# A change to a kernel

A Trainium2 kernel in Tile. Each change is traced through the code before it is run; then its result is given, and at the end why.

## The inputs

The reference program's inputs, by name, type and shape:

~~~text
x: float32 [8, 112, 256]
ctx_512: float32 [8, 375, 128]
L0_attn_Wih_q: float32 [1024, 256]
L0_attn_Whh_q: float32 [1024, 256]
L0_attn_b_q: float32 [1024]
L0_attn_Wih_k: float32 [1024, 256]
L0_attn_Whh_k: float32 [1024, 256]
L0_attn_b_k: float32 [1024]
L0_attn_Wq1: float32 [64, 256]
L0_attn_bq1: float32 [64]
L0_attn_Wq2: float32 [1024, 64]
L0_attn_bq2: float32 [1024]
L0_attn_Wk1: float32 [64, 256]
L0_attn_bk1: float32 [64]
L0_attn_Wk2: float32 [256, 64]
L0_attn_bk2: float32 [256]
L0_attn_Wv: float32 [256, 256]
L0_attn_bv: float32 [256]
L0_attn_Wo: float32 [256, 1024]
L0_xattn_Wq: float32 [256, 256]
L0_xattn_bq: float32 [256]
L0_xattn_Wk: float32 [128, 256]
L0_xattn_bk: float32 [256]
L0_xattn_Wv: float32 [128, 256]
L0_xattn_bv: float32 [256]
L0_ffn_w_gate: int32 [768, 256]
L0_ffn_w_up: int32 [768, 256]
L0_ffn_w_down: int32 [256, 768]
L1_attn_Wq: float32 [256, 256]
L1_attn_bq: float32 [256]
L1_attn_Wk: float32 [256, 256]
L1_attn_bk: float32 [256]
L1_attn_Wv: float32 [256, 256]
L1_attn_bv: float32 [256]
L1_attn_Wo: float32 [256, 256]
L1_attn_bo: float32 [256]
L1_xattn_Wq: float32 [256, 256]
L1_xattn_bq: float32 [256]
L1_xattn_Wk: float32 [128, 256]
L1_xattn_bk: float32 [256]
L1_xattn_Wv: float32 [128, 256]
L1_xattn_bv: float32 [256]
L1_xattn_Wo: float32 [256, 256]
L1_xattn_bo: float32 [256]
L1_ffn_gate_w: float32 [9, 256]
L1_ffn_dyn_gate_w: float32 [8, 128, 256]
L1_ffn_dyn_up_w: float32 [8, 128, 256]
L1_ffn_dyn_down_w: float32 [8, 256, 128]
L1_ffn_sh_gate_w: float32 [1, 512, 256]
L1_ffn_sh_up_w: float32 [1, 512, 256]
L1_ffn_sh_down_w: float32 [1, 256, 512]
L2_attn_Wq: float32 [256, 1024]
L2_attn_Wk: float32 [256, 512]
L2_attn_Wv: float32 [256, 512]
L2_attn_Wo: float32 [1024, 256]
L2_xattn_ln1_g: float32 [256]
L2_xattn_ln1_b: float32 [256]
L2_xattn_ln2_g: float32 [256]
L2_xattn_ln2_b: float32 [256]
L2_xattn_a1_wq: float32 [16, 256, 32]
L2_xattn_a1_wk: float32 [16, 256, 32]
L2_xattn_a1_wv: float32 [16, 256, 32]
L2_xattn_a1_li1_w: float32 [512, 256]
L2_xattn_a1_li1_b: float32 [256]
L2_xattn_a1_lnx_g: float32 [256]
L2_xattn_a1_lnx_b: float32 [256]
L2_xattn_a1_lny_g: float32 [256]
L2_xattn_a1_lny_b: float32 [256]
L2_xattn_a1_ln3_g: float32 [256]
L2_xattn_a1_ln3_b: float32 [256]
L2_xattn_a1_li2_w: float32 [256, 1024]
L2_xattn_a1_li2_b: float32 [1024]
L2_xattn_a1_li3_w: float32 [1024, 256]
L2_xattn_a1_li3_b: float32 [256]
L2_xattn_a2_wq: float32 [16, 256, 32]
L2_xattn_a2_wk: float32 [16, 128, 32]
L2_xattn_a2_wv: float32 [16, 128, 32]
L2_xattn_a2_li1_w: float32 [512, 256]
L2_xattn_a2_li1_b: float32 [256]
L2_xattn_a2_lnx_g: float32 [256]
L2_xattn_a2_lnx_b: float32 [256]
L2_xattn_a2_lny_g: float32 [128]
L2_xattn_a2_lny_b: float32 [128]
L2_xattn_a2_ln3_g: float32 [256]
L2_xattn_a2_ln3_b: float32 [256]
L2_xattn_a2_li2_w: float32 [256, 1024]
L2_xattn_a2_li2_b: float32 [1024]
L2_xattn_a2_li3_w: float32 [1024, 256]
L2_xattn_a2_li3_b: float32 [256]
L2_ffn_w1_w: float32 [1024, 256]
L2_ffn_w1_s: float32 [1024]
L2_ffn_w2_w: float32 [1024, 256]
L2_ffn_w2_s: float32 [1024]
L2_ffn_h1_w: float32 [1024, 1024]
L2_ffn_h1_s: float32 [1024]
L2_ffn_h2_w: float32 [1024, 1024]
L2_ffn_h2_s: float32 [1024]
L2_ffn_w3_w: float32 [256, 1024]
L2_ffn_w3_s: float32 [256]
L3_attn_Wp: float32 [256, 40]
L3_attn_bp: float32 [40]
L3_attn_Wv: float32 [256, 256]
L3_attn_Wo: float32 [256, 256]
L3_xattn_Wq: float32 [256, 256]
L3_xattn_Wkv: float32 [512, 128]
L3_xattn_Wo: float32 [256, 256]
L3_ffn_gate_w: float32 [1024, 256]
L3_ffn_up_w: float32 [1024, 256]
L3_ffn_down_w: float32 [256, 1024]
L3_ffn_s_in: float32 [1]
L3_ffn_s_in_down: float32 [1]
~~~

## The kernel

This version passes the check below. Parts that the changes do not touch are left out, as marked.

~~~python
from contextlib import ExitStack
import numpy as np
import concourse.bass as bass
import concourse.tile as tile
from concourse import bass_isa, mybir
from concourse._compat import with_exitstack
F32 = mybir.dt.float32
I32 = mybir.dt.int32
BF16 = mybir.dt.bfloat16
AF = mybir.ActivationFunctionType
ALU = mybir.AluOpType
AX = mybir.AxisListType
ET = mybir.EngineType
PSUM = bass.MemoryType.PSUM
P = 128
S, NB, D = 112, 8, 256
T = S * NB
HT = T // 2
HB = NB // 2
CTX, CH, NCH, DC = 375, 125, 3, 128
# ... lines 21 to 24 left out
TINY = 1.1754944e-38
def _fm(w):
    k, n = w.shape
    return w.reshape(k // P, P, n).transpose(1, 0, 2).reshape(P, -1)
def _col(v):
    return v.reshape(-1, P).T
def _row(v):
    return np.broadcast_to(v[None, :], (P, v.shape[0]))
def _spread(w, hd=16, to=32):
    k = w.shape[0]
# ... lines 35 to 40 stand in the diff
    return np.moveaxis(a, 2, 0).reshape(1024, *w.shape[1:])
def _pairs(w):
    rest = w.shape[1:]
    return w.reshape(2, 2, 4, 64, *rest).swapaxes(1, 2).reshape(1024, *rest)
def _paths(w):
    k = w.shape[0]
    out = np.zeros((k, 8, 32), w.dtype)
    out[:, :, :10] = np.repeat(w.reshape(k, 8, 5), 2, axis=2)
    return out.reshape(k, 256)
def _down(w):
    return w.transpose(0, 2, 1).reshape(-1, D)
def _weights(inp):
# ... lines 53 to 55 left out
    blobs = [
        [("l0a_ih_q", _fm(_gates(a("Wih_q")).T))],
        [("l0a_hh_q", _fm(_gates(a("Whh_q")).T))],
        [("l0a_ih_k", _fm(_gates(a("Wih_k")).T))],
        [("l0a_hh_k", _fm(_gates(a("Whh_k")).T))],
        [("l0a_b_q", _row(_gates(a("b_q")))), ("l0a_b_k", _row(_gates(a("b_k"))))],
        [
            ("l0a_wq2", _pairs(a("Wq2")).T),
            ("l0a_wk2", a("Wk2").T),
            ("l0a_wq1", _fm(a("Wq1").T)),
            ("l0a_wk1", _fm(a("Wk1").T)),
            ("l0a_bv", _row(a("bv"))),
        ],
        [
            ("l0a_wv", _fm(a("Wv").T)),
            ("l0x_wq", _fm(xa("Wq"))),
            ("l0x_wk", xa("Wk")),
            ("l0x_wv", xa("Wv")),
            ("l0x_bv", _row(xa("bv"))),
        ],
        [("l0a_wo", _fm(a("Wo").T))],
    ]
    ints = [_fm(f("w_gate").T), _fm(f("w_up").T), _fm(f("w_down").T)]
    v0 = [
        ("l0a_bq1", a("bq1")[:, None]),
        ("l0a_bk1", a("bk1")[:, None]),
        ("l0a_bq2", _col(_pairs(a("bq2")))),
        ("l0a_bk2", _col(a("bk2"))),
        ("l0x_bq", _col(xa("bq"))),
        ("l0x_bk", _col(xa("bk"))),
    ]
    a, xa, f = g("L1_attn"), g("L1_xattn"), g("L1_ffn")
    gate = np.concatenate([f("dyn_gate_w").reshape(-1, D), f("sh_gate_w").reshape(-1, D)]).T
    up = np.concatenate([f("dyn_up_w").reshape(-1, D), f("sh_up_w").reshape(-1, D)]).T
    down = np.concatenate([_down(f("dyn_down_w")), _down(f("sh_down_w"))])
    blobs += [
# ... lines 92 to 98 stand in the diff
        [
            ("l1x_wq", _fm(_spread(xa("Wq")))),
            ("l1x_wk", _spread(xa("Wk"))),
            ("l1x_wv", xa("Wv")),
            ("l1x_bv", _row(xa("bv"))),
        ],
        [
            ("l1x_wo", _fm(_spread(xa("Wo").T).T)),
            ("l1x_bo", _row(xa("bo"))),
            ("l1f_router", _fm(f("gate_w").T)),
        ],
    ]
    for j in range(3):
        cols = slice(512 * j, 512 * j + 512)
        blobs.append([(f"l1f_gate{j}", _fm(gate[:, cols])), (f"l1f_up{j}", _fm(up[:, cols]))])
    for j in range(2):
# ... lines 115 to 121 stand in the diff
    a, xa, f = g("L2_attn"), g("L2_xattn"), g("L2_ffn")
    def heads(w):
        return w.transpose(1, 0, 2).reshape(w.shape[1], -1)
    blobs += [
        [("l2a_wq", _fm(a("Wq")))],
        [("l2a_wk", _fm(a("Wk"))), ("l2a_wv", _fm(a("Wv")))],
        [("l2a_wo", _fm(a("Wo")))],
        [
            ("l2x_ln1_g", _row(xa("ln1_g"))),
            ("l2x_ln1_b", _row(xa("ln1_b"))),
            ("a1_li1_b", _row(xa("a1_li1_b"))),
            ("a1_li3_b", _row(xa("a1_li3_b"))),
        ],
        [("a1_wq", _fm(heads(xa("a1_wq")))), ("a1_wk", _fm(heads(xa("a1_wk"))))],
        [("a1_wv", _fm(heads(xa("a1_wv")))), ("a1_li1", _fm(xa("a1_li1_w")))],
        [("a1_li2", _fm(xa("a1_li2_w")))],
        [("a1_li3", _fm(xa("a1_li3_w")))],
        [
            ("a2_wq", _fm(heads(xa("a2_wq")))),
# ... lines 141 to 143 left out
        [
            ("a2_li1", _fm(xa("a2_li1_w"))),
# ... lines 146 to 150 left out
        [("a2_li2", _fm(xa("a2_li2_w")))],
        [("a2_li3", _fm(xa("a2_li3_w")))],
# ... lines 153 to 165 left out
    blobs += [
        [
            ("l3a_wp", _fm(_paths(a("Wp")))),
            ("l3a_wv", _fm(a("Wv"))),
            ("l3a_wo", _fm(a("Wo"))),
        ],
        [
            ("l3x_wq", _fm(_spread(xa("Wq").T))),
            ("l3x_wk", _spread(wkv[:, :D])),
            ("l3x_wv", wkv[:, D:]),
            ("l2f_w3_s", _row(inp["L2_ffn_w3_s"])),
        ],
        [("l3x_wo", _fm(_spread(xa("Wo")).T))],
    ]
    raw = [_fm(f("gate_w")), _fm(f("up_w")), _fm(f("down_w"))]
    v3 = [
        ("l3a_bp", _col(_paths(a("bp")[None])[0])),
# ... lines 183 to 186 left out
def _constants():
    f32 = np.float32
    i = np.arange(S)
    le = (i[:, None] <= i[None, :]).astype(f32)
    d = i[:, None] - i[None, :]
    k = np.where(np.abs(d) <= 3, np.exp(-(d.astype(f32) ** 2) / f32(2.0 * 0.4**2)), 0).astype(f32)
    local = k / (k.sum(axis=-1, keepdims=True) + f32(1e-10))
    inv = (1.0 / 10000.0 ** (np.arange(0, 128, 2, dtype=f32) / f32(128))).astype(f32)
    ang = np.outer(inv, i.astype(f32)).astype(f32)
    cos, sin = np.cos(ang), np.sin(ang)
    row = np.arange(P) % 32
    depth = ((row // 2)[:, None] == np.arange(5)[None, :]) & (row < 10)[:, None]
    used = row < 10
# ... lines 200 to 205 stand in the diff
        ("le", le),
        ("gt", 1 - le),
        ("localT", f32(1.0 - 0.6) * local.T),
        ("cos", np.concatenate([cos, cos])),
# ... lines 210 to 215 stand in the diff
        ("p_off", np.where(used, row % 2, 0).astype(f32)[:, None]),
    ]
def _lay(parts, cols=None):
    at, where = 0, {}
    width = cols or sum(a.shape[1] for _, a in parts)
    out = np.zeros((P, width), np.float32)
    for name, a in parts:
        assert a.dtype == np.float32, name
        out[: a.shape[0], at : at + a.shape[1]] = a
        where[name] = (at, *a.shape)
        at += a.shape[1]
    assert at <= width
    return out, where, at
def _pack(inp):
    blobs, ints, raw, vec = _weights(inp)
    laid = [_lay(b, COLS) for b in blobs]
    where = {n: (i, *w) for i, (_, ws, _) in enumerate(laid) for n, w in ws.items()}
# ... lines 233 to 245 left out
class _Ring:
    def __init__(self, nc, pool, src, where, used):
        self.nc, self.pool, self.src, self.where, self.used = nc, pool, src, where, used
        self.tiles, self.dead = [], 0
# ... lines 250 to 260 left out
    def __call__(self, name, k=None):
        i, at, rows, cols = self.where[name]
# ... lines 263 to 265 left out
class _Kernel:
    def __init__(self, ctx, tc, args, plan):
# ... lines 268 to 271 left out
        self.small = ctx.enter_context(tc.tile_pool(name="small", bufs=4))
        ring = ctx.enter_context(tc.tile_pool(name="ring", bufs=NBUF))
# ... lines 274 to 285 left out
        self.xn = pool.tile([P, NB, D], F32, tag="xn", name="xn")
        self.xnT = pool.tile([P, 2, T], F32, tag="xnT", name="xnT")
        self.ident = self.c("ident")
    def c(self, name):
        at, rows, cols = self.cw[name]
        return self.cst[:rows, at : at + cols]
    def v(self, name, i=0):
        at, rows, _ = self.vw[name]
        return self.vec[:rows, at + i : at + i + 1]
    def t(self, pool, shape, tag, dt=F32):
        self.n += 1
        return pool.tile(shape, dt, tag=tag, name=f"{tag}_{self.n}")
    def cp(self, out, in_):
        self.turn ^= 1
        if self.turn:
            self.nc.vector.tensor_copy(out, in_)
        else:
            self.nc.scalar.copy(out, in_)
    def mm(self, out, pairs):
        for i, (lhsT, rhs) in enumerate(pairs):
            self.nc.tensor.matmul(out, lhsT, rhs, start=i == 0, stop=i == len(pairs) - 1)
    def stats(self, src, rows, n, g=None):
        nc, small = self.nc, self.small
        st = self.t(small, [P, 24, 6], "st")
        mv = self.t(small, [P, 24, 2], "mv")
        va = self.t(small, [P, 24], "va")
        sd = self.t(small, [P, 24], "sd")
        rs = self.t(small, [P, 24], "rs")
        t = self.t(small, [P, 24], "nt")
        for i in range(n):
            nc.vector.bn_stats(st[:rows, i, :], src[:rows, i, :])
# ... lines 317 to 320 left out
        nc.vector.reciprocal(rs, sd)
        nc.vector.tensor_tensor(t, rs, rs, ALU.mult)
        nc.vector.tensor_tensor(t, t, va, ALU.mult)
        nc.vector.tensor_scalar(t, t, -0.5, 1.5, ALU.mult, ALU.add)
        nc.vector.tensor_tensor(rs, rs, t, ALU.mult)
        return mv, rs
    def normalise(self, src, dst, rows=S, n=NB):
        mv, rs = self.stats(src, rows, n)
        for i in range(n):
            self.nc.vector.tensor_scalar(
# ... lines 331 to 348 stand in the diff
                src[:S, half * HB + j, kc * P : (kc + 1) * P],
                self.ident[:S, :S],
            )
        return tp[:, :HT]
    def tokens(self, b, src=None):
        src = self.xnT if src is None else src
        return [src[:, k, b * S : (b + 1) * S] for k in range(src.shape[1])]
    def add_to_x(self, b, ps, row=None):
        nc = self.nc
        if row is not None:
            nc.gpsimd.tensor_tensor(self.x[:S, b, :], self.x[:S, b, :], row[:S, :], ALU.add)
        nc.vector.tensor_tensor(self.x[:S, b, :], ps, self.x[:S, b, :], ALU.add)
    def softmax_rows(self, sc, work, heads, scale, mask=None):
        nc = self.nc
        e = self.t(work, [P, 4, S], "e")[:S, :heads, :]
        mx = self.t(self.small, [P, 4], "mx")[:S, :heads]
        src = sc
        if mask is not None:
            nc.vector.tensor_tensor(e, sc, mask[:, None, :].to_broadcast([S, heads, S]), ALU.add)
            src = e
        nc.vector.tensor_reduce(mx, src, AX.X, ALU.max)
        nc.vector.tensor_tensor(e, src, mx[:, :, None].to_broadcast([S, heads, S]), ALU.subtract)
        nc.scalar.activation(e, e, AF.Exp, scale=scale)
        return e
    def heads_T(self, e, work, ps, heads, mask=None):
        nc = self.nc
        tp = self.t(ps, [P, 512], "tr")
        for j in range(heads):
            nc.tensor.transpose(tp[:S, j * S : (j + 1) * S], e[:, j, :], self.ident[:S, :S])
        eT = self.t(work, [P, 4, S], "eT")[:S, :heads, :]
        src = tp[:S, : heads * S].rearrange("p (h s) -> p h s", h=heads)
        if mask is None:
            self.cp(eT, src)
        else:
            nc.vector.tensor_tensor(eT, src, mask[:, None, :].to_broadcast([S, heads, S]), ALU.mult)
        return eT
    def scores(self, ps, qk):
        sc = self.t(ps, [P, 512], "sc")
        for j, (q, k) in enumerate(qk):
            self.mm(sc[:S, j * S : (j + 1) * S], [(q, k)])
        return sc[:S, : len(qk) * S].rearrange("p (h t) -> p h t", h=len(qk))
    def out_T(self, o, work, ps, cols):
        n = cols // P
        oT = self.t(work, [P, n, S], "oT")
        for c0 in range(0, n, 4):
            m = min(4, n - c0)
            tp = self.t(ps, [P, 512], "tr")
            for j in range(m):
                c = c0 + j
                self.nc.tensor.transpose(
                    tp[:, j * S : (j + 1) * S], o[:S, c * P : (c + 1) * P], self.ident[:S, :S]
                )
            self.cp(oT[:, c0 : c0 + m, :], tp[:, : m * S].rearrange("p (c s) -> p c s", c=m))
        return [oT[:, c, :] for c in range(n)]
    def project(self, ps, b, o_T, wo):
        out = self.t(ps, [P, 512], "mm")[:S, :D]
        self.mm(out, [(o, wo[:, c, :]) for c, o in enumerate(o_T)])
        return out
    def self_psum(self, ctx):
        return ctx.enter_context(self.tc.tile_pool(name="ps_self", bufs=2, space=PSUM))
    def l0_attn(self):
        nc, tc, w = self.nc, self.tc, self.w
        with ExitStack() as outer:
            keep = outer.enter_context(tc.tile_pool(name="l0a", bufs=1))
            hs = self.t(keep, [P, S, 2, 2, NB], "hs")
            vv = self.t(keep, [P, NB, 4, 65], "vv")
            with tc.tile_pool(name="ps_l0a", bufs=2, space=PSUM) as ps:
# ... lines 416 to 419 left out
                wv = w("l0a_wv", 2)
                nc.gpsimd.memset(vv[:S, :, :, 64:65], 1.0)
                bv = w("l0a_bv").rearrange("p (h d) -> p h d", h=4)
# ... lines 423 to 432 left out
        for half in range(2):
# ... lines 434 to 447 left out
    def lstm(self, hs, xs, ps0):
# ... lines 449 to 454 left out
        with tc.tile_pool(name="ps_lstm", bufs=2, space=PSUM) as ps, tc.tile_pool(
            name="lstm", bufs=2
        ) as work, tc.tile_pool(name="lstm_c", bufs=1) as cpool:
# ... lines 458 to 519 left out
    def l0_attend(self, hs, vv):
        nc, tc, w = self.nc, self.tc, self.w
        wo = w("l0a_wo", 8)
        with ExitStack() as ctx:
            acts = ctx.enter_context(tc.tile_pool(name="l0a_q", bufs=1))
# ... lines 525 to 566 left out
    def divided(self, out, av, hd, factor=None):
        nc = self.nc
        n = out.shape[1]
        ri = self.t(self.small, [P, 16], "ri")[:S, :n]
        nc.vector.reciprocal(ri, av[:, :, hd])
        if factor is not None:
            nc.vector.tensor_scalar(ri, ri, factor, None, ALU.mult)
        nc.vector.tensor_tensor(
            out, av[:, :, :hd], ri[:, :, None].to_broadcast([S, n, hd]), ALU.mult
        )
    def l0_xattn(self):
        nc, tc, w = self.nc, self.tc, self.w
        with ExitStack() as ctx:
            acts = ctx.enter_context(tc.tile_pool(name="l0x", bufs=1))
# ... lines 581 to 583 left out
            wq, wk, wv = w("l0x_wq", 2), w("l0x_wk"), w("l0x_wv")
            bv = w("l0x_bv")
            qT = self.t(acts, [P, 2, T], "qT")
            for half in range(2):
                cols = slice(half * HT, (half + 1) * HT)
# ... lines 589 to 592 left out
            for b in range(NB):
                cT = self.ctxT[:, b * CTX : (b + 1) * CTX]
                kT = self.t(work, [P, 2, CTX], "kT")
# ... lines 596 to 599 left out
                vb = self.t(work, [P, NCH, D], "vb")
# ... lines 601 to 604 left out
                sc = self.t(ps, [P, 512], "sc")[:S, :CTX]
                self.mm(sc, [(q, kT[:, c, :]) for c, q in enumerate(self.tokens(b, qT))])
                nm = self.t(self.small, [P, 1], "nm")[:S]
# ... lines 608 to 610 left out
                su = self.t(self.small, [P, 1], "su")[:S]
                nc.vector.tensor_reduce(su, e, AX.X, ALU.add)
                ri = self.t(self.small, [P, 1], "ri1")[:S]
                nc.vector.reciprocal(ri, su)
                eT = self.ctx_T(e, work, ps)
                av = self.t(ps, [P, 512], "av")[:S, :D]
# ... lines 617 to 621 left out
    def ctx_T(self, e, work, ps):
        tp = self.t(ps, [P, 512], "tr")
# ... lines 624 to 627 left out
        eT = self.t(work, [P, NCH, S], "xeT")[:CH]
        self.cp(eT, tp[:CH, : NCH * S].rearrange("p (c s) -> p c s", c=NCH))
        return eT
    def l0_ffn(self):
        nc, tc = self.nc, self.tc
        with ExitStack() as ctx:
            wp = ctx.enter_context(tc.tile_pool(name="l0f_w", bufs=1))
            acts = ctx.enter_context(tc.tile_pool(name="l0f", bufs=2))
            ps = ctx.enter_context(tc.tile_pool(name="ps_l0f", bufs=2, space=PSUM))
            ws = []
            for i in range(3):
# ... lines 639 to 642 left out
                ws.append(wf)
            wg, wu = (x.rearrange("p (k n) -> p k n", k=2) for x in ws[:2])
            wd = ws[2].rearrange("p (k n) -> p k n", k=6)
            self.ln_T(ps)
            for half in range(2):
                hT = self.t(acts, [P, 6, HT], "hT")
                for c in range(6):
                    gu = self.gate_up(ps, wg, wu, slice(c * P, (c + 1) * P), half)
# ... lines 651 to 653 left out
                self.ffn_out(ps, hT, [wd[:, c, :] for c in range(6)], half)
    def gate_up(self, ps, wg, wu, cols, half):
        gu = self.t(ps, [P, 2, 512], "gu")
        toks = slice(half * HT, (half + 1) * HT)
        for i, m in enumerate((wg, wu)):
            self.mm(gu[:, i, :HT], [(m[:, k, cols], self.xnT[:, k, toks]) for k in range(2)])
        return gu
    def ffn_out(self, ps, hT, wd, half):
        for j in range(HB):
# ... lines 663 to 713 stand in the diff
        acts = ctx.enter_context(tc.tile_pool(name=f"{name}_q", bufs=1))
        work = ctx.enter_context(tc.tile_pool(name=f"{name}_w", bufs=2))
        ps1 = ctx.enter_context(tc.tile_pool(name=f"ps1_{name}", bufs=1, space=PSUM))
        ps = ctx.enter_context(tc.tile_pool(name=f"ps_{name}", bufs=2, space=PSUM))
        ps4 = ctx.enter_context(tc.tile_pool(name=f"ps4_{name}", bufs=4, space=PSUM))
        values = [self.t(acts, [P, NCH, 16, 32], f"xv{i}") for i in range(2)]
        if hd < 32:
            for v in values:
                nc.gpsimd.memset(v, 0.0)
        keys = {}
        def key(b, c):
            if c == 0:
                keys[b] = self.t(work, [P, 4, CTX], "xkT")
            pm = self.t(ps1, [P, 512], "mm")[:, :CTX]
            self.mm(pm, [(wk[:, c * P : (c + 1) * P], cT[:, b * CTX : (b + 1) * CTX])])
            if bk is None:
                nc.scalar.copy(keys[b][:, c, :], pm)
            else:
                nc.scalar.activation(keys[b][:, c, :], pm, AF.Identity, bias=self.v(bk, c))
        def value(b, i):
            pm = self.t(ps1, [P, 512], "mm")[:CH, : 16 * hd]
            at = b * CTX + i * CH
            self.mm(pm, [(cT[:, at : at + CH], wv)])
            src, dst = pm.rearrange("p (h d) -> p h d", h=16), values[b % 2][:CH, i, :, :hd]
            if bv is None:
                nc.vector.tensor_copy(dst, src)
            else:
                nc.vector.tensor_tensor(dst, src, bv[:CH].rearrange("p (h d) -> p h d", h=16), ALU.add)
        qT = self.t(acts, [P, 4, T], "qT")
        def query(half, c):
            cols = slice(half * HT, (half + 1) * HT)
# ... lines 745 to 750 left out
        es, eTs, sums, avs, oTs = {}, {}, {}, {}, {}
        def score(b, c):
            toks = slice(b * S, (b + 1) * S)
            es[b, c] = [self.t(ps4, [P, 512], "sc")[:S, :CTX] for _ in range(4)]
            for j, sc in enumerate(es[b, c]):
                r = slice(32 * j, 32 * j + hd)
                self.mm(sc, [(qT[r, c, toks], keys[b][r, c, :])])
        def exponent(b, c):
            if c == 0:
                sums[b] = self.t(self.small, [P, 16], "xsu")[:S]
            for j, sc in enumerate(es[b, c]):
                nm = self.t(self.small, [P, 1], f"xnm{j}")[:S]
                nc.vector.tensor_reduce(nm, sc, AX.X, ALU.max, negate=True)
                e = self.t(work, [P, CTX], f"xe{j}")[:S]
                at = 4 * c + j
                nc.scalar.activation(e, sc, AF.Exp, bias=nm, accum_out=sums[b][:, at : at + 1])
                es[b, c][j] = e
        def turn(b, c, j):
# ... lines 769 to 774 left out
            eT = self.t(work, [P, NCH, S], f"xeT{j}")[:CH]
            src = tp[:CH, : NCH * S].rearrange("p (c s) -> p c s", c=NCH)
# ... lines 777 to 781 left out
        def attend(b, c):
            if c == 0:
                avs[b] = self.t(ps1, [P, 512], "av")
            for i in range(NCH):
                for j in range(4):
                    nc.tensor.matmul(
                        avs[b][32 * j : 32 * j + 32, c * S : (c + 1) * S],
                        values[b % 2][:CH, i, 4 * c + j, :],
                        eTs[b, c, j][:, i, :],
                        start=i == 0,
                        stop=i == NCH - 1,
                        skip_group_check=True,
                    )
            if c == 3:
                oTs[b] = self.t(work, [P, 4, S], "xoT")
                nc.scalar.copy(oTs[b], avs.pop(b)[:, : 4 * S].rearrange("p (c s) -> p c s", c=4))
                ri = self.t(self.small, [P, 16], "xri")[:S]
                nc.vector.reciprocal(ri, sums[b])
                wide = self.t(work, [P, 16, 32], "xrw")[:S]
                nc.gpsimd.tensor_copy(wide, ri[:, :, None].to_broadcast([S, 16, 32]))
                sums[b] = wide
        def divide(b):
            tp = self.t(ps, [P, 512], "tr")
            for c in range(4):
                nc.tensor.transpose(
                    tp[:, c * S : (c + 1) * S],
                    sums[b][:, 4 * c : 4 * c + 4, :].rearrange("p h d -> p (h d)"),
                    self.ident[:S, :S],
                )
            oT = oTs[b]
            nc.vector.tensor_tensor(oT, tp[:, : 4 * S].rearrange("p (c s) -> p c s", c=4), oT, ALU.mult)
        def result(b):
            finish(b, self.project(ps1, b, [oTs[b][:, c, :] for c in range(4)], wo))
# ... lines 815 to 823 left out
        with tc.manual_schedule(engines={ET.PE, ET.DVE, ET.Activation}):
# ... lines 825 to 851 left out
        bo = w("l1x_bo")
# ... lines 853 to 859 left out
    def l1_ffn(self):
        nc, tc, w = self.nc, self.tc, self.w
        with ExitStack() as ctx:
            acts = ctx.enter_context(tc.tile_pool(name="l1f", bufs=1))
# ... lines 864 to 915 left out
        m, pr, su, srt = t2("m"), t3("pr"), t2("su"), t3("srt")
# ... lines 917 to 968 left out
        mk, before = t3("mk", 9), t3("before")
# ... lines 970 to 994 left out
    def l2_attn(self):
        nc, tc, w = self.nc, self.tc, self.w
        wq, wk, wv, wo = w("l2a_wq", 2), w("l2a_wk", 2), w("l2a_wv", 2), w("l2a_wo", 8)
        scale = float(1.0 / np.sqrt(np.float32(128)))
        cos, sin = (self.c(n)[:, None, :].to_broadcast([P, HB, S]) for n in ("cos", "sin"))
        with ExitStack() as ctx:
            acts = ctx.enter_context(tc.tile_pool(name="l2a", bufs=1))
# ... lines 1002 to 1004 left out
            for half in range(2):
                toks = slice(half * HT, (half + 1) * HT)
                qT = self.t(acts, [P, 8, HT], "qT")
                kT = self.t(acts, [P, 4, HT], "kT")
                for out, m, n in ((qT, wq, 8), (kT, wk, 4)):
                    for c in range(n):
                        pm = self.t(ps, [P, 512], "mm")[:, :HT]
                        self.mm(pm, [(m[:, k, c * P : (c + 1) * P], self.xnT[:, k, toks]) for k in range(2)])
                        src = pm.rearrange("p (b s) -> p b s", b=HB)
# ... lines 1014 to 1022 left out
                for j in range(HB):
                    b = half * HB + j
                    cols = slice(j * S, (j + 1) * S)
                    vb = self.t(work, [P, 4, P], "vb")
# ... lines 1027 to 1030 left out
                    for g in range(2):
                        hs = range(g * 4, g * 4 + 4)
                        sc = self.scores(ps, [(qT[:, h, cols], kT[:, h // 2, cols]) for h in hs])
                        e = self.softmax_rows(sc, work, 4, scale, self.c("causal"))
                        ri = self.row_sums(e, 4)
                        eT = self.heads_T(e, work, ps, 4)
                        av = self.t(ps, [P, 512], "av")[:S].rearrange("p (h d) -> p h d", h=4)
# ... lines 1038 to 1042 left out
                    oT = self.out_T(o.rearrange("p h d -> p (h d)"), work, ps, 1024)
                    self.add_to_x(b, self.project(ps, b, oT, wo))
        w.done("l2a_wo")
    def row_sums(self, e, heads):
        ri = self.t(self.small, [P, 4], "rsum")[:S, :heads]
        self.nc.vector.tensor_reduce(ri, e, AX.X, ALU.add)
        self.nc.vector.reciprocal(ri, ri)
        return ri
# ... lines 1051 to 1054 left out
    def affine_T(self, out, pf, ln):
        def evac(tp, kc, half):
            self.nc.vector.tensor_scalar(
                out[:, kc, half * HT : (half + 1) * HT], tp,
                self.v(f"{pf}_{ln}_g", kc), self.v(f"{pf}_{ln}_b", kc), ALU.mult, ALU.add,
            )
        return evac
    def l2_xattn(self):
        nc, tc, w = self.nc, self.tc, self.w
        with ExitStack() as outer:
            keep = outer.enter_context(tc.tile_pool(name="l2x", bufs=1))
            x1 = self.t(keep, [P, NB, D], "x1")
            xo = self.t(keep, [P, NB, D], "xo")
            self.normalise(self.x, self.xn)
            self.normalise(self.xn, x1)
            self.affine_rows(x1, w("l2x_ln1_g"), w("l2x_ln1_b"))
            self.a1_attend(x1, xo)
            self.mha_mlp("a1", xo)
            for b in range(NB):
                nc.vector.tensor_tensor(xo[:S, b, :], xo[:S, b, :], x1[:S, b, :], ALU.add)
            w.done("a1_li3")
            self.normalise(xo, x1)
            self.affine_rows(x1, w("l2x_ln2_g"), w("l2x_ln2_b"))
            self.a2_attend(x1, xo)
            self.mha_mlp("a2", xo)
            for b in range(NB):
                nc.vector.tensor_tensor(self.x[:S, b, :], self.x[:S, b, :], x1[:S, b, :], ALU.add)
                nc.vector.tensor_tensor(self.x[:S, b, :], self.x[:S, b, :], xo[:S, b, :], ALU.add)
            w.done("a2_li3")
    def attended(self, xo, x1, bias, b, ps):
        nc = self.nc
        nc.gpsimd.tensor_tensor(xo[:S, b, :], x1[:S, b, :], bias[:S, :], ALU.add)
        nc.vector.tensor_tensor(xo[:S, b, :], ps, xo[:S, b, :], ALU.add)
    def a1_attend(self, x1, xo):
# ... lines 1089 to 1137 stand in the diff
        with ExitStack() as ctx:
            keep = ctx.enter_context(tc.tile_pool(name="a2", bufs=1))
            yT = self.t(keep, [P, NB * CTX], "yT")
            with tc.tile_pool(name="a2_c", bufs=1) as pool, tc.tile_pool(
                name="ps_a2c", bufs=2, space=PSUM
            ) as ps:
                cx = self.t(pool, [P, NB * NCH, DC], "cx")
                nc.gpsimd.dma_start(cx[:CH], self.args["in_ctx"].rearrange("(n p) d -> p n d", p=CH))
                self.normalise(cx, cx, CH, NB * NCH)
                for b in range(NB):
                    tp = self.t(ps, [P, 512], "tr")
                    for c in range(NCH):
                        nc.tensor.transpose(
                            tp[:, c * CH : (c + 1) * CH], cx[:CH, b * NCH + c, :], self.ident[:CH, :CH]
# ... lines 1152 to 1156 left out
                self.normalise(x1, self.xn)
            self.cross(
                "a2", yT,
                lambda ps, half: self.transposed(self.xn, ps, self.affine_T(self.xnT, "a2", "lnx"), (half,)),
                w("a2_wq", 2), w("a2_wk"), w("a2_wv"), li1, 32, float(32**-0.5),
                lambda b, ps: self.attended(xo, x1, w("a2_li1_b"), b, ps), ctx,
            )
    def mha_mlp(self, pf, xo):
        nc, tc, w = self.nc, self.tc, self.w
        li2, li3, b3 = w(f"{pf}_li2", 2), w(f"{pf}_li3", 8), w(f"{pf}_li3_b")
        with ExitStack() as ctx:
            acts = ctx.enter_context(tc.tile_pool(name=f"{pf}_m", bufs=2))
# ... lines 1169 to 1171 left out
            for half in range(2):
                toks = slice(half * HT, (half + 1) * HT)
# ... lines 1174 to 1188 left out
        self.wq = [self.t(pool, [P, 2048], f"wq{i}", BF16) for i in range(3)]
        self.igs = self.t(pool, [P, 4], "igs")
    def l2_ffn(self):
        nc, tc, w = self.nc, self.tc, self.w
        with ExitStack() as ctx:
            acts = ctx.enter_context(tc.tile_pool(name="l2f", bufs=2))
# ... lines 1195 to 1199 left out
            for half in range(2):
                toks = slice(half * HT, (half + 1) * HT)
# ... lines 1202 to 1209 left out
            for n in ("h1", "h2"):
                src, hT = hT, self.t(acts, [P, 8, T], "hT")
                for j in range(4):
                    m = w(f"l2f_{n}_{j}", 8)
                    for i in range(2):
                        c = 2 * j + i
                        for half in range(2):
                            toks = slice(half * HT, (half + 1) * HT)
# ... lines 1218 to 1231 left out
    def l3_attn(self):
        nc, tc, w = self.nc, self.tc, self.w
        wp, wv, wo = w("l3a_wp", 2), w("l3a_wv", 2), w("l3a_wo", 2)
        with ExitStack() as ctx:
            acts = ctx.enter_context(tc.tile_pool(name="l3a", bufs=1))
# ... lines 1237 to 1298 left out
    def quantise(self, pool, src, dst, rows, n, gs, amax=None):
# ... lines 1300 to 1310 left out
        sc, st, z = sm("s"), sm("t"), sm("z")
# ... lines 1312 to 1358 left out
    def l3_ffn(self):
# ... lines 1360 to 1362 left out
        with ExitStack() as ctx:
            acts = ctx.enter_context(tc.tile_pool(name="l3f", bufs=1))
# ... lines 1365 to 1447 left out
~~~

## The check

Each version is built for the chip and then run in the instruction-level simulator with its race detector on. The run must end, and the outputs must be finite and agree with the reference within bounds. A version can fail by a data race, a semaphore race, a deadlock, NaN or inf, wrong values, a read of memory that it has not written, or a refusal by the build. The simulator fills memory that was never written with NaN and refuses most reads of bytes that still belong to an earlier tile. Tile gives a tile its slot at its first write; tiles of one tag take their slots in the order in which the code first writes them, while other ready work may be reordered; a deadlock over slots is found when the kernel is built.

## Change 1, to the kernel above

~~~diff
--- before.py
+++ after.py
@@ -35,6 +35,7 @@
     out = np.zeros((k, 16, to), w.dtype)
     out[:, :, :hd] = w.reshape(k, 16, hd)
     return out.reshape(k, 16 * to)
+_SHIFT = np.tile(np.arange(32) == 16, 16).astype(np.float32)
 def _gates(w):
     i, f, g, o = np.split(w, 4, axis=0)
     a = np.stack([i, f, o, g]).reshape(4, 2, 4, 32, *w.shape[1:])
@@ -92,7 +93,7 @@
         [("l1a_wq", _fm(_spread(a("Wq").T))), ("l1a_wk", _fm(_spread(a("Wk").T)))],
         [
             ("l1a_wv", _fm(a("Wv").T)),
-            ("l1a_wo", _fm(a("Wo").T)),
+            ("l1a_wo", _fm(_spread(a("Wo")).T)),
             ("l1a_bv", _row(a("bv"))),
             ("l1a_bo", _row(a("bo"))),
         ],
@@ -115,7 +116,7 @@
         blobs.append([(f"l1f_down{j}", _fm(down[768 * j : 768 * j + 768]))])
     v1 = [
         ("l1a_bq", _col(_spread(a("bq")[None])[0])),
-        ("l1a_bk", _col(_spread(a("bk")[None])[0])),
+        ("l1a_bk", _col(_spread(a("bk")[None])[0] + _SHIFT)),
         ("l1x_bq", _col(_spread(xa("bq")[None])[0])),
         ("l1x_bk", _col(_spread(xa("bk")[None])[0])),
     ]
@@ -200,6 +201,7 @@
     pick = np.zeros((P, 16, 32), f32)
     for r in range(16):
         pick[16 * np.arange(8) + r, r, np.arange(8)] = 1
+    sums = (np.arange(P)[:, None] == 32 * np.arange(4)[None, :] + 16).astype(f32)
     return [
         ("ident", np.eye(P, dtype=f32)),
         ("causal", np.where(le.T > 0, f32(0), f32(NEG))),
@@ -210,6 +212,7 @@
         ("sin", np.concatenate([sin, -sin])),
         ("ones", np.ones((S, S), f32)),
         ("pick", pick.reshape(P, 512)),
+        ("sums", sums),
         ("first", np.broadcast_to(np.arange(8, 0, -1, dtype=f32)[None], (P, 8))),
         ("depth", depth.astype(f32)),
         ("p_sign", np.where(used, 1 - 2 * (row % 2), 0).astype(f32)[:, None]),
@@ -331,18 +334,18 @@
                 dst[:rows, i, :], src[:rows, i, :], mv[:rows, i, 0:1], rs[:, i : i + 1],
                 ALU.subtract, ALU.mult,
             )
-    def transposed(self, src, ps, evac, halves=(0, 1)):
+    def transposed(self, src, ps, evac, halves=(0, 1), tag="tr"):
         for half in halves:
             for kc in range(2):
-                evac(self.turned(src, ps, kc, half), kc, half)
-    def ln_T(self, ps, half=None):
+                evac(self.turned(src, ps, kc, half, tag), kc, half)
+    def ln_T(self, ps, half=None, tag="tr"):
         for h in (0, 1) if half is None else (half,):
             bs = slice(h * HB, (h + 1) * HB)
             self.normalise(self.x[:, bs, :], self.xn[:, bs, :], n=HB)
             for kc in range(2):
-                self.cp(self.xnT[:, kc, h * HT : (h + 1) * HT], self.turned(self.xn, ps, kc, h))
-    def turned(self, src, ps, kc, half):
-        tp = self.t(ps, [P, 512], "tr")
+                self.cp(self.xnT[:, kc, h * HT : (h + 1) * HT], self.turned(self.xn, ps, kc, h, tag))
+    def turned(self, src, ps, kc, half, tag="tr"):
+        tp = self.t(ps, [P, 512], tag)
         for j in range(HB):
             self.nc.tensor.transpose(
                 tp[:, j * S : (j + 1) * S],
@@ -663,51 +666,129 @@
             pm = self.t(ps, [P, 512], "mm")[:S, :D]
             self.mm(pm, [(hT[:, c, j * S : (j + 1) * S], m) for c, m in enumerate(wd)])
             self.add_to_x(half * HB + j, pm)
+    def head_scores(self, ps, q, k, hd):
+        sc = [self.t(ps, [P, 512], f"s{j}")[:S, : 4 * S].rearrange("p (c t) -> p c t", c=4) for j in range(4)]
+        for c in range(4):
+            for j in range(4):
+                r = slice(32 * j, 32 * j + hd)
+                self.mm(sc[j][:, c, :], [(q(r, c), k(r, c))])
+        return sc
+    def shifts(self, sc, nm, at):
+        for j in range(4):
+            self.nc.vector.tensor_reduce(nm[:S, :, j, at], sc[j], AX.X, ALU.max, negate=True)
+    def chunks_T(self, ps, src):
+        tp = self.t(ps, [P, 512], "tr")
+        for c in range(4):
+            self.nc.tensor.transpose(
+                tp[:, c * S : (c + 1) * S], src[:S, c].rearrange("p j d -> p (j d)"), self.ident[:S, :S]
+            )
+        return tp[:, : 4 * S].rearrange("p (c s) -> p c s", c=4)
+    def weighted(self, ps, eT, vb):
+        av = self.t(ps, [P, 512], "av")[:, : 4 * S].rearrange("p (c s) -> p c s", c=4)
+        for c in range(4):
+            for j in range(4):
+                self.nc.tensor.matmul(
+                    av[32 * j : 32 * j + 32, c, :], vb[:S, 4 * c + j, :], eT[j][:, c, :],
+                    start=True, stop=True, skip_group_check=True,
+                )
+        return av
     def l1_attn(self):
         nc, tc, w = self.nc, self.tc, self.w
-        wq, wk, wv, wo = w("l1a_wq", 2), w("l1a_wk", 2), w("l1a_wv", 2), w("l1a_wo", 2)
+        wq, wk, wv, wo = w("l1a_wq", 2), w("l1a_wk", 2), w("l1a_wv", 2), w("l1a_wo", 4)
         bv, bo = w("l1a_bv").rearrange("p (h d) -> p h d", h=16), w("l1a_bo")
         with ExitStack() as ctx:
             acts = ctx.enter_context(tc.tile_pool(name="l1a", bufs=1))
             work = ctx.enter_context(tc.tile_pool(name="l1a_w", bufs=2))
-            ps = self.self_psum(ctx)
-            self.ln_T(ps)
+            ps1 = ctx.enter_context(tc.tile_pool(name="ps1_l1a", bufs=1, space=PSUM))
+            ps = ctx.enter_context(tc.tile_pool(name="ps_l1a", bufs=2, space=PSUM))
             qT = self.t(acts, [P, 4, T], "qT")
             kT = self.t(acts, [P, 4, T], "kT")
-            for half in range(2):
+            vbs = [self.t(acts, [P, 16, 32], f"vb{i}") for i in range(2)]
+            nms = [self.t(acts, [P, 4, 4, 32], f"nm{i}") for i in range(2)]
+            for t in nms + vbs:
+                nc.gpsimd.memset(t, 0.0)
+            for vb in vbs:
+                nc.gpsimd.memset(vb[:S, :, 16:17], 1.0)
+            def query_key(half, c, which):
                 cols = slice(half * HT, (half + 1) * HT)
-                for out, m, name, scale in ((qT, wq, "q", 0.25), (kT, wk, "k", 1.0)):
-                    for c in range(4):
-                        pm = self.t(ps, [P, 512], "mm")[:, :HT]
-                        self.mm(pm, [(m[:, k, c * P : (c + 1) * P], self.xnT[:, k, cols]) for k in range(2)])
-                        nc.vector.tensor_scalar(
-                            out[:, c, cols], pm, self.v(f"l1a_b{name}", c), scale, ALU.add, ALU.mult
-                        )
-            for b in range(NB):
-                cols = slice(b * S, (b + 1) * S)
-                vb = self.t(work, [P, 16, 17], "vb")
-                nc.gpsimd.memset(vb[:S, :, 16:17], 1.0)
+                out, m, name, scale = ((qT, wq, "q", 0.25), (kT, wk, "k", 1.0))[which]
+                pm = self.t(ps, [P, 512], "mm")[:, :HT]
+                self.mm(pm, [(m[:, k, c * P : (c + 1) * P], self.xnT[:, k, cols]) for k in range(2)])
+                nc.vector.tensor_scalar(out[:, c, cols], pm, self.v(f"l1a_b{name}", c), scale, ALU.add, ALU.mult)
+            def value(b):
                 pm = self.t(ps, [P, 512], "mm")[:S, :D]
                 self.mm(pm, [(x, wv[:, k, :]) for k, x in enumerate(self.tokens(b))])
                 nc.vector.tensor_tensor(
-                    vb[:S, :, :16], pm.rearrange("p (h d) -> p h d", h=16), bv[:S], ALU.add
+                    vbs[b % 2][:S, :, :16], pm.rearrange("p (h d) -> p h d", h=16), bv[:S], ALU.add
                 )
-                lv = self.t(ps, [P, 512], "mm")[:S, :D].rearrange("p (h d) -> p h d", h=16)
-                self.mm(lv, [(self.c("localT"), vb[:S, :, :16])])
-                av = self.t(ps, [P, 512], "av")[:S, :272].rearrange("p (h d) -> p h d", h=16)
-                for g in range(4):
-                    r = slice(32 * g, 32 * g + 16)
-                    sc = self.scores(ps, [(qT[r, i, cols], kT[r, i, cols]) for i in range(4)])
-                    e = self.softmax_rows(sc, work, 4, 1.0)
-                    eT = self.heads_T(e, work, ps, 4)
-                    for i in range(4):
-                        h = i * 4 + g
-                        self.mm(av[:, h, :], [(eT[:, i, :], vb[:S, h, :])])
-                o = self.t(work, [P, 16, 16], "o")
-                self.divided(o[:S], av, 16, 0.6)
-                nc.vector.tensor_tensor(o[:S], lv, o[:S], ALU.add)
-                oT = self.out_T(o.rearrange("p h d -> p (h d)"), work, ps, D)
-                self.add_to_x(b, self.project(ps, b, oT, wo), bo)
+            scs, eTs, oTs, lvs, wides, qas = {}, {}, {}, {}, {}, {}
+            def score(b):
+                cols = slice(b * S, (b + 1) * S)
+                scs[b] = self.head_scores(ps1, lambda r, c: qT[r, c, cols], lambda r, c: kT[r, c, cols], 16)
+                self.shifts(scs[b], nms[b % 2], 16)
+            def shifted(b):
+                tp = self.chunks_T(ps1, nms[b % 2])
+                qas[b] = self.t(work, [P, 4, S], "qa")
+                nc.vector.tensor_tensor(qas[b], tp, qT[:, :, b * S : (b + 1) * S], ALU.add)
+            def exponent(b):
+                cols = slice(b * S, (b + 1) * S)
+                qa = qas.pop(b)
+                sT = self.head_scores(ps1, lambda r, c: kT[r, c, cols], lambda r, c: qa[r, c, :], 17)
+                eTs[b] = []
+                for j in range(4):
+                    eT = self.t(work, [P, 4, S], f"eT{j}")[:S]
+                    nc.scalar.activation(eT, sT[j], AF.Exp)
+                    eTs[b].append(eT)
+            def attend(b):
+                av = self.weighted(ps1, eTs.pop(b), vbs[b % 2])
+                oTs[b] = self.t(work, [P, 4, S], "oT")
+                nc.scalar.copy(oTs[b], av)
+                lvs[b] = self.t(ps, [P, 512], "mm")[:, : 4 * S].rearrange("p (c s) -> p c s", c=4)
+                for c in range(4):
+                    vc = vbs[b % 2][:S, 4 * c : 4 * c + 4, :].rearrange("p h d -> p (h d)")
+                    self.mm(lvs[b][:, c, :], [(vc, self.c("localT"))])
+                su = self.t(ps1, [P, 512], "tr")[:S, :16]
+                for c in range(4):
+                    self.mm(su[:, 4 * c : 4 * c + 4], [(oTs[b][:, c, :], self.c("sums"))])
+                ri = self.t(self.small, [P, 16], "xri")[:S]
+                nc.vector.reciprocal(ri, su)
+                wides[b] = self.t(work, [P, 4, 4, 32], "wide")
+                nc.gpsimd.tensor_scalar(
+                    wides[b][:S].rearrange("p c j d -> p (c j) d"),
+                    ri[:, :, None].to_broadcast([S, 16, 32]), 0.6, None, ALU.mult,
+                )
+            def divide(b):
+                tp = self.chunks_T(ps1, wides.pop(b))
+                nc.vector.tensor_tensor(oTs[b], tp, oTs[b], ALU.mult)
+                nc.vector.tensor_tensor(oTs[b], lvs.pop(b), oTs[b], ALU.add)
+            def result(b):
+                oT = oTs.pop(b)
+                self.add_to_x(b, self.project(ps, b, [oT[:, c, :] for c in range(4)], wo), bo)
+            self.ln_T(ps, 0, "mm")
+            for c in range(4):
+                for which in range(2):
+                    query_key(0, c, which)
+            value(0)
+            self.ln_T(ps, 1, "mm")
+            with tc.manual_schedule(engines={ET.PE, ET.DVE, ET.Activation}):
+                for b in range(NB):
+                    score(b)
+                    if b > 0:
+                        attend(b - 1)
+                    shifted(b)
+                    if b + 1 < NB:
+                        value(b + 1)
+                    if b > 0:
+                        divide(b - 1)
+                    exponent(b)
+                    if b > 0:
+                        result(b - 1)
+                    if b < 4:
+                        query_key(1, b, 0)
+                        query_key(1, b, 1)
+                attend(NB - 1)
+                divide(NB - 1)
+                result(NB - 1)
         w.done("l1a_wo")
     def cross(self, name, cT, qsrc, wq, wk, wv, wo, hd, scale, finish, ctx, bq=None, bk=None, bv=None):
         nc, tc = self.nc, self.tc
@@ -1089,49 +1170,105 @@
         nc, tc, w = self.nc, self.tc, self.w
         wq, wk, wv, li1 = w("a1_wq", 2), w("a1_wk", 2), w("a1_wv", 2), w("a1_li1", 4)
         scale = float(32**-0.5)
+        ones, gt = self.c("ones"), self.c("gt")
         with ExitStack() as ctx:
             acts = ctx.enter_context(tc.tile_pool(name="a1", bufs=1))
             work = ctx.enter_context(tc.tile_pool(name="a1_w", bufs=2))
-            ps = self.self_psum(ctx)
+            ps1 = ctx.enter_context(tc.tile_pool(name="ps1_a1", bufs=1, space=PSUM))
             ynT = self.t(acts, [P, 2, T], "ynT")
-            self.normalise(x1, self.xn)
+            qT = self.t(acts, [P, 4, T], "qT")
+            kT = self.t(acts, [P, 4, T], "kT")
+            nm = self.t(acts, [P, 4, 4, 32], "nm")
+            nc.gpsimd.memset(nm, 0.0)
             ex, ey = self.affine_T(self.xnT, "a1", "lnx"), self.affine_T(ynT, "a1", "lny")
             def both(tp, kc, half):
                 ex(tp, kc, half)
                 ey(tp, kc, half)
-            self.transposed(self.xn, ps, both)
-            for half in range(2):
-                toks = slice(half * HT, (half + 1) * HT)
-                qT = self.t(acts, [P, 4, HT], "qT")
-                kT = self.t(acts, [P, 4, HT], "kT")
-                for out, m, src in ((qT, wq, self.xnT), (kT, wk, ynT)):
-                    for c in range(4):
-                        pm = self.t(ps, [P, 512], "mm")[:, :HT]
-                        self.mm(pm, [(m[:, k, c * P : (c + 1) * P], src[:, k, toks]) for k in range(2)])
-                        self.cp(out[:, c, :], pm)
-                for j in range(HB):
-                    b = half * HB + j
-                    cols = slice(j * S, (j + 1) * S)
-                    vb = self.t(work, [P, 512], "vb")
-                    pm = self.t(ps, [P, 512], "mm")[:S]
-                    self.mm(pm, [(y, wv[:, k, :]) for k, y in enumerate(self.tokens(b, ynT))])
-                    self.cp(vb[:S], pm)
-                    o = self.t(work, [P, 4, 4, 32], "o")
-                    for g in range(4):
-                        r = slice(32 * g, 32 * g + 32)
-                        sc = self.scores(ps, [(qT[r, i, cols], kT[r, i, cols]) for i in range(4)])
-                        e = self.softmax_rows(sc, work, 4, scale)
-                        ri = self.row_sums(e, 4)
-                        eT = self.heads_T(e, work, ps, 4, self.c("gt"))
-                        av = self.t(ps, [P, 512], "av")[:S, :P].rearrange("p (h d) -> p h d", h=4)
-                        for i in range(4):
-                            h = i * 4 + g
-                            self.mm(av[:, i, :], [(eT[:, i, :], vb[:S, h * 32 : h * 32 + 32])])
-                        nc.vector.tensor_tensor(
-                            o[:S, :, g, :], av, ri[:, :, None].to_broadcast([S, 4, 32]), ALU.mult
-                        )
-                    oT = self.out_T(o.rearrange("p i g d -> p (i g d)"), work, ps, 512)
-                    self.attended(xo, x1, w("a1_li1_b"), b, self.project(ps, b, oT, li1))
+            def query_key(half, c, which):
+                cols = slice(half * HT, (half + 1) * HT)
+                out, m, src = ((qT, wq, self.xnT), (kT, wk, ynT))[which]
+                pm = self.t(ps1, [P, 512], "mm")[:, :HT]
+                self.mm(pm, [(m[:, k, c * P : (c + 1) * P], src[:, k, cols]) for k in range(2)])
+                (nc.vector.tensor_copy, nc.scalar.copy)[which](out[:, c, cols], pm)
+            scs, vbs, eTs, mTs, oTs, rds, nTs = {}, {}, {}, {}, {}, {}, {}
+            def value(b):
+                vbs[b] = self.t(work, [P, 16, 32], "vb")
+                pm = self.t(ps1, [P, 512], "mm")[:S]
+                self.mm(pm, [(y, wv[:, k, :]) for k, y in enumerate(self.tokens(b, ynT))])
+                nc.scalar.copy(vbs[b][:S], pm.rearrange("p (h d) -> p h d", h=16))
+            def score(b):
+                cols = slice(b * S, (b + 1) * S)
+                scs[b] = self.head_scores(ps1, lambda r, c: qT[r, c, cols], lambda r, c: kT[r, c, cols], 32)
+                self.shifts(scs[b], nm, 0)
+            def shifted(b):
+                tp = self.chunks_T(ps1, nm)
+                nTs[b] = self.t(work, [P, 4, S], "nT")
+                nc.vector.tensor_copy(nTs[b], tp)
+            def exponent(b):
+                cols = slice(b * S, (b + 1) * S)
+                nT = nTs.pop(b)
+                sT = [
+                    self.t(ps1, [P, 512], f"s{j}")[:S, : 4 * S].rearrange("p (c t) -> p c t", c=4)
+                    for j in range(4)
+                ]
+                for c in range(4):
+                    for i in range(2):
+                        for j in range(4):
+                            r, r1 = slice(32 * j, 32 * j + 32), slice(32 * j, 32 * j + 1)
+                            lhsT, rhs = ((kT[r, c, cols], qT[r, c, cols]), (ones[r1, :], nT[r1, c, :]))[i]
+                            nc.tensor.matmul(sT[j][:, c, :], lhsT, rhs, start=i == 0, stop=i == 1)
+                eTs[b], mTs[b] = [], []
+                for j in range(4):
+                    eT = self.t(work, [P, 4, S], f"eT{j}")[:S]
+                    nc.scalar.activation(eT, sT[j], AF.Exp, scale=scale)
+                    mT = self.t(work, [P, 4, S], f"mT{j}")[:S]
+                    nc.gpsimd.tensor_tensor(mT, eT, gt[:, None, :].to_broadcast([S, 4, S]), ALU.mult)
+                    eTs[b].append(eT)
+                    mTs[b].append(mT)
+            def denominators(b):
+                su = self.t(ps1, [P, 512], "su")[:, : 4 * S]
+                for j, eT in enumerate(eTs.pop(b)):
+                    nc.tensor.matmul(
+                        su[32 * j : 32 * j + 32, :], ones[:, :32], eT.rearrange("p c s -> p (c s)"),
+                        start=True, stop=True, skip_group_check=True,
+                    )
+                rds[b] = self.t(work, [P, 4, S], "rd")
+                nc.vector.reciprocal(rds[b], su.rearrange("p (c s) -> p c s", c=4))
+            def attend(b):
+                av = self.weighted(ps1, mTs.pop(b), vbs.pop(b))
+                oTs[b] = self.t(work, [P, 4, S], "oT")
+                nc.vector.tensor_tensor(oTs[b], av, rds.pop(b), ALU.mult)
+            def result(b):
+                oT = oTs.pop(b)
+                self.attended(xo, x1, w("a1_li1_b"), b, self.project(ps1, b, [oT[:, c, :] for c in range(4)], li1))
+            self.normalise(x1, self.xn)
+            self.transposed(self.xn, ps1, both, (0,))
+            for c in range(4):
+                for which in range(2):
+                    query_key(0, c, which)
+            value(0)
+            self.transposed(self.xn, ps1, both, (1,))
+            with tc.manual_schedule(engines={ET.PE, ET.DVE, ET.Activation}):
+                for b in range(NB):
+                    score(b)
+                    if b < 4:
+                        query_key(1, b, 0)
+                    if b > 0:
+                        denominators(b - 1)
+                    if b > 1:
+                        result(b - 2)
+                    shifted(b)
+                    if b < 4:
+                        query_key(1, b, 1)
+                    exponent(b)
+                    if b > 0:
+                        attend(b - 1)
+                    if b + 1 < NB:
+                        value(b + 1)
+                denominators(NB - 1)
+                result(NB - 2)
+                attend(NB - 1)
+                result(NB - 1)
     def a2_attend(self, x1, xo):
         nc, tc, w = self.nc, self.tc, self.w
         li1 = w("a2_li1", 4)
~~~

### Trace

1. Hunks in order.
- `_SHIFT`: 512 float32 values, one at index 16 of every 32.
- `l1a_wo`: `_fm(_spread(Wo).T)`, 1024 columns instead of 512.
- `l1a_bk`: `_SHIFT` added.
- Constant `sums`, [128, 4].
- `ln_T`, `transposed`, `turned`: a PSUM tag argument.
- `head_scores`, `shifts`, `chunks_T`, `weighted`: tags s0 to s3, tr, av.
- `l1_attn`: rewritten, pools `ps1_l1a` (1 buffer) and `ps_l1a` (2), persistent `vbs` and `nms`, a `manual_schedule` loop.
- `a1_attend`: rewritten, pool `ps1_a1`, tags tr, mm, s0 to s3, su, av, and a similar loop.

2. Blob width. The blob is now 512 + 1024 + 256 + 256 = 2048 columns. `l1a_wq` and `l1a_wk` together already fill 2 × 1024 = 2048 in one blob under the same `COLS`, so it fits. `w("l1a_wo", 4)` gives [128, 4, 256], matching four chunks in `project`. The `sums` blob has no fixed width.

3. PSUM banks. `l1_attn`: s0, s1, s2, s3, tr, av are 6, plus mm × 2, so 8. Does `ln_T` open a second tr pair? It is passed "mm", so no. `a1_attend`: tr, mm, s0 to s3, su, av at one buffer are 8. Each tile is at most 512 fp32, one bank. Exactly full in both.

4. SBUF, bytes per partition before padding. `l1_attn`: qT and kT 28672, vbs 4096, nms 4096; work (qa 1792, eT 7168, oT 1792, wide 2048) × 2 = 25600; total 62464. `cross` for l1x takes 12288 + 14336 + 42432 = 69056, which is more. `a1_attend`: 7168 + 28672 + 2048 = 37888, work (2048 + 1792 + 7168 + 7168 + 1792 + 1792) × 2 = 43520; 81408 beside x1 and xo. The a2 stage has yT 12000 + 69056 = 81056 beside the same x1 and xo. Before padding, the new peak exceeds that by 352 bytes, plus 16 for `sums`. `NBUF` and the other residents are not printed, so the total cannot be formed; a small residual doubt stays.

5. Does the max shift in L1 arrive at the right row? `kT` row 32j+16 is (0 + 1) × 1.0 = 1, since the spread weight is zero there. `qT` row 32j+16 is 0. `shifts` writes `nm[:S, :, j, 16]`, [112, 4], minus the row maximum for head 4c+j. `chunks_T` puts `nm[s, c, j, 16]` at partition 32j+16 of chunk c, and `qa` adds it to qT. With hd 17, `kT[r]` against `qa[r]` gives k·q minus max, as [key, query]. Every nm byte transposed comes from the memset or from `shifts`. The exponent is at most about 0.

6. L1 values and sums. Each `vbs` tile is memset to 0, then column 16 to 1, then `value` writes columns 0 to 15. `weighted` writes av rows 32j to 32j+31, so over j and c all 128 rows and 448 columns are written; row 32j+16 holds the denominator. `sums` is one at p = 32j+16, so `su[:, 4c+j]` is that denominator. `wide` is 0.6/sum over 32 columns, transposed to rows 32j+d. Local term: `vc.T @ localT` is [feature, query], the transpose of the old product. Row 16 ends non-zero, but the spread `wo` has zero there. Heads 4c+j agree throughout.

7. a1 values. `ones[r1, :]` with r1 starting at 0, 32, 64, 96: ones has 112 rows, so 96:97 is inside. `nT[32j]` is the negative maximum, accumulated by i=1 onto i=0. Per bank s_j, c=0 starts and finishes before c=1 starts, so the next start's clear of written-bits, which the Trainium skill's PSUM page says spans the whole bank, touches no open group. `gt[:, None, :]` multiplies [key, query], the old orientation after `heads_T`. Denominators use unmasked eT, as `row_sums(e)` did; the 32 ones columns replicate each sum over its quadrant, so all 128 su rows are written before `reciprocal`. `li1` row c·128 + 32j + d is head 4c+j.

8. Do row tiles collide in one bank? The PSUM page warns that two TensorE writes from different row tiles must not access the same bank at the same time. `head_scores` gives row tile 32j its own s_j, and the K=1 matmul of index j starts at that same 32j. Other matmuls into tr, mm, su and av use 112 or 128 rows. In `weighted` and `denominators` only the column tile differs, with disjoint partitions, which that page allows.

9. Persistent buffers in L1. `value(b+1)` writes `vbs[(b+1) % 2]`, the buffer of b-1. At b=1, `attend(0)` reads buffer 0 for av and lv before `value(2)` in the code; at b=6, `attend(5)` precedes `value(7)`. The Tile dependency holds the DVE write behind those reads. `nms[b % 2]` is read by `shifted(b)` two scores before its rewrite; a1's single nm is read by `shifted(b)` before `score(b+1)`.

10. Fixed-order deadlock in L1. At b=1: `score(1)` needs s_j, freed by the exps of `exponent(0)`. `attend(0)` takes av, one mm slot for lv, and tr for su; su is freed by the reciprocal, which DVE meets before the qa add. `shifted(1)` takes tr. `value(2)` takes the other mm slot and is evacuated before `divide(0)`, which frees lv. `result(0)` and both `query_key(1, 1, ·)` follow. GpSimd's `wide` depends only on `ri`. Tail: attend(7), divide(7), result(7). No later instruction gates an earlier one.

11. Fixed order in a1. At b=2: `denominators(1)` frees eT of 1, `result(0)` frees oT 0, `exponent(2)` allocates a second mT beside mT 1, `attend(1)` frees mT 1 and vb 1, then `value(3)` allocates beside vb 2. Two buffers suffice. The single mm is used in turn by query_key, result, query_key, value, each evacuated on DVE or ACT in the same order. Tail: denominators(7), result(6), attend(7), result(7).

12. Is half 1 ready? In both loops `query_key(1, b, ·)` covers c = 0 to 3 during b = 0 to 3, before `score(4)`; the half-1 transposes precede `value(4)` at b=3.

13. Legality. GpSimd touches only SBUF (`ri`, `wide`, eT, mT, gt, x). Each new DVE operation has at most one PSUM tensor input. All new operands are fp32.

14. Weighing. The riskiest access is the reuse of `vbs[b % 2]`, closed by `attend(b - 1)` standing before `value(b + 1)`. The tight PSUM count is exactly eight. The remaining doubt is a1's unformed SBUF total. No traced step leads to a failure, so the forecast is a pass.

Verdict before the run: it passes the check (chance of passing: 84 in 100).

### Result

The version passed the check. It also gave the right result on a Trainium2 chip.

## Why change 1 passed

A near version deadlocked:

~~~text
DeadlockException: Deadlock detected!
Tile w28_14690 (needed by I-14691, InstDMACopy from kernel.py::259) is waiting for a slot of tag 'w' of pool 'ring' (bufs=8); all of that tag's slots are held by w20_12285, w21_12287, w22_12289, w23_12291, w24_12293, w25_13241, w26_13243, w27_13245.
Tile vb_3343_13580 (needed by I-13584, InstTensorCopy from kernel.py::1198) is waiting for a slot of tag 'vb' of pool 'a1_w' (bufs=2); all of that tag's slots are held by vb_3313_13439, vb_3321_13484.
Tile mm_3349_13599 (needed by I-13600, InstMatmult from kernel.py::309) is waiting for a slot of tag 'mm' of pool 'ps1_a1' (bufs=1); all of that tag's slots are held by mm_3344_13581.
[cut]
~~~

From that version to this one:

~~~diff
--- before.py
+++ after.py
@@ -1252,6 +1252,6 @@
                 for b in range(NB):
                     score(b)
-                    if b + 1 < NB:
-                        value(b + 1)
+                    if b < 4:
+                        query_key(1, b, 0)
                     if b > 0:
                         denominators(b - 1)
@@ -1260,10 +1260,10 @@
                     shifted(b)
                     if b < 4:
-                        query_key(1, b, 0)
+                        query_key(1, b, 1)
                     exponent(b)
                     if b > 0:
                         attend(b - 1)
-                    if b < 4:
-                        query_key(1, b, 1)
+                    if b + 1 < NB:
+                        value(b + 1)
                 denominators(NB - 1)
                 result(NB - 2)
~~~

In `a1_attend` the tightest place is tag `vb`: two slots in `a1_w`, while `value(b + 1)` wants a third from b = 1 on. The slot of `vb` 0 is released only after `weighted` in `attend(0)` reads it. The passing order puts `attend(b - 1)` directly before `value(b + 1)`, so the slot's last reader precedes its next writer.

The near version called `value(b + 1)` right after `score(b)`. Counting `self.t` calls ties its message to b = 1. `vb_3313` and `vb_3321` are values 0 and 1, `vb_3343` is value 2, `mm_3344` its PSUM tile, and `mm_3349` belongs to `query_key(1, 1, 0)`.

ACT's copy in `value(2)` waits for a `vb` slot. `mm_3344` cannot be released until that copy runs, and `ps1_a1` has one `mm`. PE stands at the matmul into `mm_3349`, ahead of `attend(0)`, the reader that would release `vb_3313`. The code fixes this order with `manual_schedule`. The waiting `ring` tile `w28_14690` is likely downstream.

The deciding rule comes from the code and the message: under a fixed engine order, the reader that frees a slot must not stand behind work that waits for the write that needs it. The passing order also lets each `mm` be evacuated before its next user.

The trace in hindsight. The result bears out the forecast. Step 11 decided it: "`attend(1)` frees mT 1 and vb 1, then `value(3)` allocates beside vb 2", together with the single `mm` being evacuated in order.

Step 10 is false in "GpSimd's `wide` depends only on `ri`": `wide` has two slots, so from `attend(2)` on it also needs the transposes of `divide(0)` and later ones. These come earlier in the order, so the conclusion stands. Step 13's list "(`ri`, `wide`, eT, mT, gt, x)" omits the memset targets `vbs`, `nms`, `nm`, the bias rows, and `x1` and `xo` in `attended`; all are in SBUF.

Step 4's totals recount correctly before padding (62464, 69056, 81408, 81056). Its open SBUF total rested on left-out lines, and the build that passed settles it.

To carry over. When a software-pipelined loop is placed under a fixed engine order, check for each pool tag that the last reader of the slot to be reused stands before the new tile's first write on every engine. Include any single-buffer PSUM tile that this write must evacuate.
